# A change to a kernel

A Trainium2 kernel in Tile. Each change is traced through the code before it is run; then its result is given, and at the end why.

## The inputs

The reference program's inputs, by name, type and shape:

~~~text
x: float32 [2, 512, 64, 64]
L0_conv_W_q: float32 [512, 512]
L0_conv_b_q: float32 [512]
L0_conv_W_kv: float32 [512, 1024]
L0_conv_b_kv: float32 [1024]
L0_conv_temperature: float32 [8, 1, 1]
L0_conv_query_embedding: float32 [8, 1, 64]
L0_conv_learnable_tokens: float32 [8, 64, 9]
L0_conv_learnable_bias: float32 [8, 1, 9]
L0_conv_W_sr: float32 [512, 512]
L0_conv_b_sr: float32 [512]
L0_conv_ln_g: float32 [512]
L0_conv_ln_b: float32 [512]
L0_conv_W_proj: float32 [512, 512]
L0_conv_b_proj: float32 [512]
L1_conv_w_q: float32 [512, 512]
L1_conv_w_off1: float32 [64]
L1_conv_b_off1: float32 [64]
L1_conv_w_off2: float32 [2, 64]
L1_conv_w_kv: float32 [1024, 512]
L1_conv_w_out: float32 [512, 512]
L1_conv_b_out: float32 [512]
L2_conv_w1: float32 [32, 512]
L2_conv_b1: float32 [32]
L2_conv_w2: float32 [512, 32]
L2_conv_b2: float32 [512]
L3_conv_Wq: float32 [512, 512]
L3_conv_Wk: float32 [512, 512]
L3_conv_Wv: float32 [512, 512]
L3_conv_Wo: float32 [512, 512]
L3_conv_proj: float32 [256, 64]
~~~

## The kernel

This version passes the check below. Parts that the changes do not touch are left out, as marked.

~~~python
from contextlib import ExitStack
from itertools import chain, cycle, islice
import concourse.bass as bass
import concourse.tile as tile
from concourse import mybir
from concourse._compat import with_exitstack
F32 = mybir.dt.float32
I32 = mybir.dt.int32
AF = mybir.ActivationFunctionType
ALU = mybir.AluOpType
AX = mybir.AxisListType
PSUM = bass.MemoryType.PSUM
P = 128
C = 512
KC = C // P
W = 64
N = W * W
TB = 512
NB = N // TB
NT = TB // P
# ... lines 21 to 25 left out
(C_ID, C_GRP, C_MEAN, C_ONE, C_E2, C_TAP, C_Y, C_X, C_MH, C_ROW, C_TAPW, C_E32, C_SR,
# ... lines 27 to 37 left out
def in_turn(*gens):
    gens = list(gens)
    while gens:
        gens = [g for g in gens if next(g, gens) is not gens]
class General:
    risk = None
    def __init__(self, tc, cst, vec):
        self.tc, self.nc = tc, tc.nc
        self.cst, self.vec = cst, vec
        self.ident = cst[:, C_ID:C_ID + P]
# ... lines 48 to 52 left out
    def group_stats(self, X, sp, pp, mv=None):
        nc = self.nc
        if mv is None:
# ... lines 56 to 61 left out
        ps = pp.tile([P, TB], F32, name="mm")
# ... lines 63 to 69 left out
        ps = pp.tile([P, TB], F32, name="mm")
# ... lines 71 to 73 left out
        nc.gpsimd.tensor_tensor(rstd, var, self.mhalf[:, :KC], ALU.pow)
# ... lines 75 to 78 left out
    def shift_bias(self, dst, w, nmean, pp, add=None):
        nc = self.nc
        oc_n = dst.shape[1]
        ps = pp.tile([P, TB], F32, name="mm")
# ... lines 83 to 86 left out
        if add is None:
# ... lines 88 to 92 left out
        ps = pp.tile([P, TB], F32, name="mm")
# ... lines 94 to 97 left out
    def project(self, ps, w, X, blk):
        for kc in range(KC):
            self.nc.tensor.matmul(ps, w[:, kc, :], X[:, kc, blk * TB:(blk + 1) * TB],
                                  start=(kc == 0), stop=(kc == KC - 1))
    def head_norm(self, out, raw, sq, sp, pp):
        nc = self.nc
        n = raw.free_size() // P
        ps = pp.tile([P, TB], F32, name="mm")
# ... lines 106 to 110 left out
        nc.gpsimd.tensor_tensor(rn[:, :2 * n], rn[:, :2 * n], self.mhalf[:, :2 * n], ALU.pow)
        re = sp.tile([P, 2 * NT, HD], F32, name="hn_re", bufs=1)
        nc.vector.tensor_copy(re[:, :2 * n], bcast(rn[:, :2 * n], 2, HD))
        ps = pp.tile([P, TB], F32, name="mm")
        for t in range(n):
            nc.tensor.transpose(ps[:, t * P:(t + 1) * P],
                                re[:, 2 * t:2 * t + 2].rearrange("p h c -> p (h c)"), self.ident)
# ... lines 118 to 127 left out
    def weighted(self, psO, prob, vals, h, sp, pp):
        nc = self.nc
        pTs = []
        for k2 in range(2):
            pT = sp.tile([P, TB], F32, name="pT", bufs=2)
            pTs.append(pT)
            ps = pp.tile([P, TB], F32, name="mm")
            for t in range(NT):
                nc.tensor.transpose(ps[:, t * P:(t + 1) * P], prob[:, t, k2 * P:(k2 + 1) * P],
                                    self.ident)
            if k2:
                nc.vector.tensor_copy(pT, ps)
            else:
                nc.scalar.copy(pT, ps)
# ... lines 142 to 144 left out
    def layer0(self, X, Y, sp_scale, tokT, d):
        tc, nc, vec = self.tc, self.nc, self.vec
        with tc.tile_pool(name="l0", bufs=1) as sp:
            xs = sp.tile([P, KC, NK], F32, name="xs")
            with tc.tile_pool(name="l0a", bufs=1) as wp, \
# ... lines 150 to 152 left out
                nmean, rstd, _ = self.group_stats(X, sp, pp)
                self.pooled_tokens(X, xs, w, nmean, rstd, wp, pp)
            with tc.tile_pool(name="l0b", bufs=2) as wp, \
# ... lines 156 to 165 left out
                for i, (_, attend) in enumerate(steps):
                    ahead = [steps[i + 1][0]()] if i + 1 < len(steps) else []
                    in_turn(attend(), *ahead)
# ... lines 169 to 184 left out
    def pooled_tokens(self, X, xs, w, nmean, rstd, wp, pp):
# ... lines 186 to 189 left out
        for blk in range(NB):
            for oc in range(KC):
                ps = pp.tile([P, TB], F32, name="mm")
                self.project(ps, w[:, :, oc * P:(oc + 1) * P], X, blk)
# ... lines 194 to 202 left out
        ps = pp.tile([P, TB], F32, name="mm")
# ... lines 204 to 209 left out
        ps = pp.tile([P, TB], F32, name="mm")
# ... lines 211 to 216 left out
        nc.gpsimd.tensor_tensor(rs, rs, self.mhalf[:, :2], ALU.pow)
        ps = pp.tile([P, TB], F32, name="mm")
        for t in range(2):
            nc.tensor.matmul(ps[:, t * P:(t + 1) * P], rs[:, t:t + 1].to_broadcast([P, P]),
                             self.ident, start=True, stop=True)
# ... lines 222 to 225 left out
    def local_chunk(self, X, Y, cc, xs, nmean, rstd, sp_scale, tokT, taps, d, wp, pps, pp, ppo):
# ... lines 227 to 229 left out
        def setup():
            w3 = wp.tile([P, 3, KC, P], F32, name="w3")
            for i, src in enumerate((d["W_q"][:, c0:c0 + P], d["W_kv"][:, c0:c0 + P],
# ... lines 233 to 258 left out
            for t in range(2):
                nc.tensor.transpose(ps[:, t * P:(t + 1) * P], vraw[:, t * P:(t + 1) * P],
                                    self.ident)
# ... lines 262 to 276 left out
        def projected(i, blk):
            ps = pp.tile([P, TB], F32, name="mm")
            self.project(ps, own["w3"][:, i], X, blk)
# ... lines 280 to 284 left out
        def keys(blk):
            kx = wp.tile([P, 10, W + 2], F32, name="kx", bufs=3)
            vx = wp.tile([P, 10, W + 2], F32, name="vx", bufs=3)
            halo[blk] = kx, vx
# ... lines 289 to 291 left out
            self.project(ps, own["w3"][:, 2], X, blk)
# ... lines 293 to 295 left out
            self.head_norm(kx[:, 1:9, 1:W + 1], raw, sq, wp, pp)
            for i, t in enumerate((kx, vx)):
# ... lines 298 to 307 left out
        def prepare(blk):
# ... lines 309 to 313 left out
            kx = halo[blk][0]
# ... lines 315 to 328 left out
            for k in range(9):
                dy, dx = divmod(k, 3)
                pr = wp.tile([P, TB], F32, name="prod", bufs=3)
                nc.vector.tensor_tensor(
                    pr.rearrange("p (y x) -> p y x", x=W),
                    qs.rearrange("p (y x) -> p y x", x=W),
                    kx[:, dy:dy + 8, dx:dx + W], ALU.mult)
# ... lines 336 to 340 left out
            nc.scalar.copy(loc, ps[:18, :])
            ps = pp.tile([P, TB], F32, name="mm")
            for t in range(NT):
                nc.tensor.transpose(ps[:, t * 18:(t + 1) * 18], loc[:, t * P:(t + 1) * P],
                                    self.ident[:18, :18])
            locT = wp.tile([P, NT, 18], F32, name="locT")
            nc.scalar.copy(locT, ps[:, :NT * 18].rearrange("p (t k) -> p t k", k=18))
            made[blk] = qs, lt, locT
            yield
        def attend(blk):
            qs, lt, locT = made.pop(blk)
# ... lines 352 to 379 left out
            for t in range(NT):
                nc.tensor.transpose(ps[:18, t * P:(t + 1) * P], locT[:, t, :], self.ident)
# ... lines 382 to 399 left out
    def layer1(self, X, Y, d):
# ... lines 401 to 405 left out
        with tc.tile_pool(name="l1", bufs=1) as sp:
# ... lines 407 to 411 left out
            with tc.tile_pool(name="l1f", bufs=1) as fp:
                feats = fp.tile([P, KC, NK], F32, name="feats")
                with tc.tile_pool(name="l1a", bufs=1) as wp, \
# ... lines 415 to 418 left out
                    nmean, rstd, _ = self.group_stats(X, sp, pp)
# ... lines 420 to 423 left out
                with tc.tile_pool(name="l1q", bufs=4, space=PSUM) as pp:
# ... lines 425 to 431 left out
                    for t in range(2):
# ... lines 433 to 436 left out
                        nc.scalar.copy(vals[:, t, :], ps)
            nc.vector.tensor_scalar(bq, bq, HD ** -0.5, None, ALU.mult)
            with tc.tile_pool(name="l1b", bufs=2) as wp, \
# ... lines 440 to 442 left out
                for blk in range(NB):
                    att = wp.tile([P, KC, TB], F32, name="att")
                    for cc in range(KC):
                        ps = pp.tile([P, TB], F32, name="mm")
                        self.project(ps, wq[:, :, cc * P:(cc + 1) * P], X, blk)
# ... lines 448 to 466 left out
                        nc.scalar.copy(att[:, cc, :], psO)
                    self.add_projected(X, wo, att, blk, pp, vec[:, V_BOUT:V_BOUT + KC])
    def add_projected(self, X, w, att, blk, pp, bias=None):
        nc = self.nc
        for oc in range(KC):
# ... lines 472 to 476 left out
            if bias is None:
# ... lines 478 to 557 left out
        ps = pp.tile([P, TB], F32, name="mm")
# ... lines 559 to 563 left out
        ps = pp.tile([P, TB], F32, name="mm")
# ... lines 565 to 593 left out
    def spread_max(self, out, in_, axis):
# ... lines 595 to 602 left out
        nc.scalar.copy(e_out, e_in)
    def pool_chunk(self, X, Y, cc, c0, d0, wts, sp, ppa):
# ... lines 605 to 609 left out
        for j in range(1, 7):
# ... lines 611 to 624 left out
            nc.vector.tensor_scalar(dg, self.ident, wts[:, j, cc:cc + 1], None, ALU.mult)
            p2 = Y[:, 2 + j % 2, :]
            for b in range(NB):
                if j == 1:
                    acc = ppa.tile([P, TB], F32, name="acc")
                    accs.append(acc)
# ... lines 631 to 635 left out
    def layer3(self, X, Y, d, dst, after_keys):
        tc, nc, vec = self.tc, self.nc, self.vec
        load = lambda w, name: nc.sync.dma_start(w, d[name].rearrange("(kc p) o -> p kc o", p=P))
        with tc.tile_pool(name="l3", bufs=1) as sp:
# ... lines 640 to 646 left out
            with tc.tile_pool(name="l3w", bufs=2) as ww:
# ... lines 648 to 651 left out
                with tc.tile_pool(name="l3a", bufs=1) as wp:
                    diag = wp.tile([P, N // P, NH], F32, name="diag")
                    with tc.tile_pool(name="l3p", bufs=2, space=PSUM) as pps, \
                            tc.tile_pool(name="l3q", bufs=4, space=PSUM) as pp:
                        nmean, rstd, _ = self.group_stats(X, sp, pp)
# ... lines 657 to 670 left out
    def feature_keys(self, X, Y, wk, nmean, rstd, proj, e2h, diag, wp, pps, pp):
# ... lines 672 to 676 left out
        for blk in range(NB):
            for cc in range(KC):
                ps = pp.tile([P, TB], F32, name="mm")
                self.project(ps, wk[:, :, cc * P:(cc + 1) * P], X, blk)
# ... lines 681 to 690 left out
        ps = pp.tile([P, TB], F32, name="mm")
        nc.tensor.transpose(ps[:NH, :P], t8, self.ident)
        m8 = wp.tile([NH, 1], F32, name="m8")
        nc.vector.tensor_reduce(m8, ps[:NH, :P], AX.X, ALU.max)
        ps = pp.tile([P, TB], F32, name="mm")
        nc.tensor.matmul(ps[:, :NH], m8.to_broadcast([NH, P]), self.ident[:NH, :NH], start=True,
# ... lines 697 to 703 left out
        ps = pp.tile([P, TB], F32, name="mm")
# ... lines 705 to 708 left out
    def context(self, X, Y, wv, nmean, rstd, proj, diag, ctxm, ksum, wp, pps, pp):
# ... lines 710 to 741 left out
        for g in range(NH):
            ps = pp.tile([P, TB], F32, name="mm")
            for m in range(2):
                nc.tensor.transpose(ps[:, m * HD:(m + 1) * HD], acc[:HD, g, m * P:(m + 1) * P],
                                    self.ident[:HD, :HD])
            nc.scalar.copy(ctxm[:, :, g, :], ps[:, :P].rearrange("p (m c) -> p m c", m=2))
        for i in range(0, NH, 2):
# ... lines 749 to 752 left out
            nc.scalar.copy(ksum[:, i:i + 2, :], ps.rearrange("p (h m) -> p h m", h=2))
    def feature_queries(self, X, wq, wo, nmean, rstd, proj, e2h, ctxm, ksum, dst, wp, pps, pp, ppo):
# ... lines 755 to 758 left out
        for blk in range(NB):
            att = wp.tile([P, KC, TB], F32, name="att", bufs=1)
            for cc in range(KC):
                ps = pp.tile([P, TB], F32, name="mm")
                self.project(ps, wq[:, :, cc * P:(cc + 1) * P], X, blk)
# ... lines 764 to 788 left out
                nc.scalar.copy(att[:, cc, :], psO)
# ... lines 790 to 811 left out
class Net(General):
# ... lines 813 to 824 left out
        ps = pp.tile([P, TB], F32, name="mm")
# ... lines 826 to 831 left out
    def layer1(self, X, Y, d):
        tc, nc, vec = self.tc, self.nc, self.vec
        with tc.tile_pool(name="l1", bufs=1) as sp:
# ... lines 835 to 840 left out
            with tc.tile_pool(name="l1a", bufs=1) as wp, \
# ... lines 842 to 845 left out
                nmean, rstd, _ = self.group_stats(X, sp, pp, self.mv)
# ... lines 847 to 851 left out
            with tc.tile_pool(name="l1c", bufs=1) as late:
# ... lines 853 to 868 left out
                with tc.tile_pool(name="l1b", bufs=2) as wp, \
# ... lines 870 to 877 left out
                    for i in range(len(steps) + 2):
# ... lines 879 to 882 left out
                        if 1 <= i <= len(steps):
                            blk, cc = steps[i - 1]
                            self.attended(Y[:, cc, blk * TB:(blk + 1) * TB], probs.pop(i - 1),
# ... lines 886 to 895 left out
    def query_and_sample(self, X, Y, wq, bq, ycoord, hatx, feats, top, wp, pp, ppk):
# ... lines 897 to 902 left out
        def query(blk):
            for cc in range(KC):
                ps = pp.tile([P, TB], F32, name="mm")
                self.project(ps, wq[:, :, cc * P:(cc + 1) * P], X, blk)
# ... lines 907 to 911 left out
        for blk in range(NB):
            if blk + 1 < NB:
                query(blk + 1)
            for t in range(blk * NT, (blk + 1) * NT):
# ... lines 916 to 924 left out
                for cc in range(KC):
                    nc.tensor.transpose(ps[:, cc * P:(cc + 1) * P], Y[:, cc, t * P:(t + 1) * P],
                                        self.ident)
                q = wp.tile([P, C], F32, name="q_tok", bufs=2)
                nc.scalar.copy(q, ps)
# ... lines 930 to 938 left out
    def layer2(self, X, Y, d):
        self.ahead = ExitStack()
        self.w3 = self.ahead.enter_context(self.tc.tile_pool(name="l3w", bufs=2))
# ... lines 942 to 949 left out
    def pool_chunk(self, X, Y, cc, c0, d0, wts, sp, ppa):
# ... lines 951 to 955 left out
        def add(w, src, j):
            dg = sp.tile([P, P], F32, name="dg", bufs=3)
            nc.scalar.activation(dg, self.ident, AF.Copy, scale=w)
# ... lines 959 to 982 left out
        sums = sp.tile([P, 2, NB], F32, name="pool_sums", bufs=2)
        shift = sp.tile([P, 1], F32, name="pool_shift", bufs=2)
        for b in range(NB):
            xx = x2[:, b * TB:(b + 1) * TB]
            nc.scalar.activation(xx, accs[b], AF.Identity, bias=d0[:, cc:cc + 1],
                                 accum_out=sums[:, 0, b:b + 1])
            if b == 0:
                nc.scalar.mul(shift, sums[:, 0, 0:1], -1.0 / TB)
            junk = sp.tile([P, TB], F32, name="pool_sq", bufs=2)
            nc.scalar.activation(junk, xx, AF.Square, bias=shift, accum_out=sums[:, 1, b:b + 1])
        total = sp.tile([P, 2], F32, name="pool_total", bufs=2)
        nc.vector.tensor_reduce(total, sums, AX.X, ALU.add)
# ... lines 995 to 1006 left out
        ps = pp.tile([P, TB], F32, name="mm")
# ... lines 1008 to 1016 left out
    def exponentials(self, q, keys, wp, pp):
        nc = self.nc
        prob = [[wp.tile([P, TB], F32, name="prob", bufs=8) for _ in range(2)] for _ in range(2)]
        for j in range(2):
            pS = [pp.tile([P, TB], F32, name="mm") for _ in range(2)]
# ... lines 1022 to 1026 left out
        total = [wp.tile([P, TB], F32, name="total", bufs=4) for _ in range(2)]
# ... lines 1028 to 1045 left out
    def layer3(self, X, Y, d, dst, after_keys):
        tc, nc, vec = self.tc, self.nc, self.vec
        with tc.tile_pool(name="l3", bufs=1) as sp:
# ... lines 1049 to 1056 left out
            ends = sp.tile([P, 2, P], F32, name="ends")
            row2 = sp.tile([P, P], F32, name="row2")
            nc.sync.dma_start(row2, d["row2"])
            with tc.tile_pool(name="l3b", bufs=2) as wp:
                queries = Queries(self, X, proj, e2h, ctxm, ksum, ends, wp)
# ... lines 1062 to 1067 left out
                with tc.tile_pool(name="l3f", bufs=1) as fp, \
# ... lines 1069 to 1072 left out
        self.ahead.close()
    def projected_squares(self, X, w, bias, blk, out, sqs, wp, pp):
        nc = self.nc
        for cc in range(KC):
            ps = pp.tile([P, TB], F32, name="mm")
            self.project(ps, w[:, :, cc * P:(cc + 1) * P], X, blk)
# ... lines 1079 to 1082 left out
            sqs.append(sq)
            yield
    def half_norm_columns(self, sqs, e2h, wp, pp):
        nc = self.nc
        ps = pp.tile([P, TB], F32, name="mm")
        for cc in range(KC):
            nc.tensor.matmul(ps[32 * cc:32 * cc + 32, :], e2h, sqs[cc], start=True, stop=True)
        rows = sqs[0]
        nc.scalar.copy(rows, ps)
        yield
        ps = pp.tile([P, TB], F32, name="mm")
        for t in range(NT):
            nc.tensor.transpose(ps[:, t * P:(t + 1) * P], rows[:, t * P:(t + 1) * P], self.ident)
        yield ps.rearrange("p (t c r) -> p t c r", t=NT, r=32)[:, :, :, :2]
        yield
    def token_scores(self, k, proj, pp):
        nc = self.nc
        pS = [[], []]
        for i in range(2):
            for h in range(2):
                pS[h].append(pp.tile([P, 2, NK], F32, name="mm"))
# ... lines 1104 to 1110 left out
    def key_context(self, X, Y, d, nmean, rstd, mv, row2, queries, kp, wp, pp):
# ... lines 1112 to 1126 left out
        def prepare(blk):
# ... lines 1128 to 1133 left out
            norms = self.half_norm_columns(sqs, e2h, wp, pp)
            for t in range(NT):
                if t:
                    cols = next(norms)
# ... lines 1138 to 1152 left out
        def contract(blk):
            ks, ed, va = made.pop(blk)
            kf = {}
            for cc in range(KC):
                pS = self.token_scores(ks[:, cc], proj, pp)
                for h in range(2):
# ... lines 1159 to 1173 left out
                    else:
                        for part in halves:
                            nc.gpsimd.tensor_tensor(a, a, part, ALU.add)
# ... lines 1177 to 1193 left out
    def contexts(self, top, acc, asum, vmean, row2, queries, kp, pp):
# ... lines 1195 to 1197 left out
        ps = pp.tile([P, TB], F32, name="mm")
        nc.tensor.transpose(ps[:NH, :P], t8, self.ident)
# ... lines 1200 to 1202 left out
        ps = pp.tile([P, TB], F32, name="mm")
        nc.tensor.matmul(ps[:, :NH], m8.to_broadcast([NH, P]), self.ident[:NH, :NH], start=True,
# ... lines 1205 to 1213 left out
        for j in range(2):
            ps = pp.tile([P, TB], F32, name="mm")
            for cc in range(KC):
                nc.tensor.transpose(ps[:, cc * P:(cc + 1) * P], acc[:, cc, j * P:(j + 1) * P],
                                    self.ident)
# ... lines 1219 to 1228 left out
        ends = queries.ends
        for i, src in enumerate((ctxm, bcast(ksum, 3, HD))):
# ... lines 1231 to 1234 left out
            for cc in range(KC):
                lo = 32 * cc if i else 32 * ((cc + 1) % KC)
                q = slice(lo, lo + 32)
                mine = self.cst[q, C_ROW:C_ROW + P] if i else row2[q, :]
                nc.vector.scalar_tensor_tensor(ends[q, i, :], ps[q, cc * P:(cc + 1) * P], 1e-4,
                                               mine, ALU.mult, ALU.mult)
        yield
    def risky(self, sp, limit):
        nc = self.nc
        with self.tc.tile_pool(name="risk", bufs=1, space=PSUM) as pp:
# ... lines 1245 to 1247 left out
            nc.tensor.transpose(ps[:1, :P], top, self.ident)
# ... lines 1249 to 1253 left out
class Queries:
    def __init__(self, net, X, proj, e2h, ctxm, ksum, ends, wp):
        self.net, self.nc, self.X, self.proj, self.e2h = net, net.nc, X, proj, e2h
        self.ctxm, self.ksum, self.ends, self.wp = ctxm, ksum, ends, wp
# ... lines 1258 to 1260 left out
        self.wide = new([P, NT, P], "wide")
        self.nc.gpsimd.memset(self.wide, 0.0)
# ... lines 1263 to 1278 left out
    def prepare(self, blk, pp):
        nc, net, tops, lost, wide = self.nc, self.net, self.tops, self.lost, self.wide
        qs, sqs = self.wp.tile([P, KC, TB], F32, name="k"), []
        ts = slice(blk * NT, (blk + 1) * NT)
        for _ in net.projected_squares(self.X, self.wq, self.bq, blk, qs, sqs, self.wp, pp):
# ... lines 1284 to 1292 left out
        norms = net.half_norm_columns(sqs, self.e2h, self.wp, pp)
        next(norms)
        yield
        cols = next(norms)
# ... lines 1297 to 1299 left out
        w = wide.rearrange("p t (c r) -> p t c r", r=32)
        nc.scalar.activation(w[:, :, :, :2], src, AF.Exp)
        nc.scalar.copy(w[:, :, 1:, 2:4], w[:, :, :3, :2])
        nc.scalar.copy(w[:, :, 0, 2:4], w[:, :, 3, :2])
        yield
        ps = pp.tile([P, TB], F32, name="mm")
        for t in range(NT):
            nc.tensor.transpose(ps[:, t * P:(t + 1) * P], wide[:, t, :], net.ident)
        rows = self.wp.tile([P, TB], F32, name="lost_rows")
        nc.scalar.copy(rows, ps)
        self.made[blk] = qs, rows
        yield
    def attend(self, blk, ratio, dst, fp, pp, ppo, ppd):
        nc, X, ends, ctxm, ksum = self.nc, self.X, self.ends, self.ctxm, self.ksum
        qs, rows = self.made.pop(blk)
        made_f, sums = {}, {}
        for i in range(KC + 1):
            if i < KC:
                made_f[i] = f = self.features(qs[:, i], fp, pp)
                sums[i] = [fp.tile([P, TB], F32, name="qf_sum", bufs=2) for h in range(2)]
                for h, t in enumerate(sums[i]):
# ... lines 1321 to 1324 left out
            if i:
                cc = i - 1
                f = made_f.pop(cc)
# ... lines 1328 to 1330 left out
                for ch in heads:
                    for i2, ps in ((1, psD), (0, psO)):
                        lo = 32 * cc if i2 else 32 * ((cc + 1) % KC)
                        nc.tensor.matmul(ps[ch, :], ends[lo:lo + 4, i2, ch], rows[lo:lo + 4, :],
                                         start=True, stop=False)
                for j in range(2):
                    for h, ch in enumerate(heads):
                        nc.tensor.matmul(psO[ch, :], ctxm[:, j, 2 * cc + h, :], f[h][j],
                                         start=False, stop=(j == 1))
                for h, ch in enumerate(heads):
                    g = 2 * cc + h
                    nc.tensor.matmul(psD[ch, :], ksum[:, 0, g:g + 1].to_broadcast([P, HD]),
                                     sums[cc][h], start=False, stop=True)
# ... lines 1344 to 1355 left out
    def features(self, q, wp, pp):
        nc, proj = self.nc, self.proj
        f = [[wp.tile([P, TB], F32, name="qf", bufs=8) for _ in range(2)] for _ in range(2)]
        for j in range(2):
            pS = [pp.tile([P, TB], F32, name="mm") for _ in range(2)]
# ... lines 1361 to 1367 left out
class Lent:
    def __init__(self, ap):
        self.ap, self.at = ap, 0
    def take(self, shape):
# ... lines 1372 to 1378 left out
        return a.rearrange(f"p ({' '.join(names)}) -> p {' '.join(names)}",
                           **dict(zip(names, shape[1:])))
    def ring(self, shape, n):
        return cycle([self.take(shape) for _ in range(n)]).__next__
class Local:
    UT = 2 * TB
    UY = UT // W
    UN = N // UT
    def __init__(self, net, X, Y, sp_scale, d, wp, yp, pp, ppt, pps):
        self.net, self.nc, self.vec, self.cst = net, net.nc, net.vec, net.cst
        self.X, self.sp_scale, self.d = X, sp_scale, d
        self.wp, self.pp, self.ppt, self.pps = wp, pp, ppt, pps
# ... lines 1391 to 1396 left out
        self.kx, self.vx = (whole.take([P, R, R]) for _ in range(2))
# ... lines 1398 to 1401 left out
        self.prods = [whole.take([P, self.UT])] + [new([P, self.UT], f"prod{i}") for i in range(2)]
        self.tok = whole.take([P, KC, 32])
        late = new([P, 12 * TB + 3 * TB], "late")
        part = Lent(late)
        self.prob = part.ring([P, TB], 4)
        self.att = part.ring([P, self.UT], 2)
        self.els = part.ring([P, TB], 2)
        self.recips = part.ring([P, TB], 2)
        self.lts = part.ring([P, TB], 3)
        self.first = Lent(late[:, :12 * TB])
        self.gelus = Lent(late[:, 12 * TB:]).ring([P, TB], 3)
        self.raw_w = [w.rearrange("p (kc o) -> p kc o", kc=KC)
                      for w in (weighed, flat[:, 6144:8192])]
        self.w_sr = qs[:, :KC * C].rearrange("p (kc o) -> p kc o", kc=KC)
        self.fold = flat[:, :6144].rearrange("p (i kc o) -> p i kc o", i=3, kc=KC)
        self.kp = new([P, KC, NK], "kp")
        self.vp = new([P, 2, C], "vp")
        self.qn = new([P, self.UT], "qn")
        self.w3 = new([P, 3, KC, P], "w3")
        self.sq = [new([P, TB], f"sq{i}") for i in range(4)]
        self.tapb = new([P, 9, P], "tapb")
        self.half = new([P, 32], "mhalf32")
        self.wide = new([P, NT, P], "wide")
        self.qb = new([P, KC], "qe_scaled")
        self.bias = {i: new([P, KC], "b_" + i) for i in "qkv"}
        self.raw = {"k": self.kraw, "q": self.qn}
        self.w, self.lt, self.el, self.out = {}, {}, {}, {}
        load = lambda w, src: nc.sync.dma_start(w, src.rearrange("(kc p) o -> p kc o", p=P))
        load(self.w_sr, d["W_sr"])
        for i, src in enumerate((d["W_q"], d["W_kv"][:, :C], d["W_kv"][:, C:])):
            load(self.fold[:, i], src)
        for i in range(2):
            load(self.raw_w[i], d["W_kv"][:, i * C:(i + 1) * C])
        nc.sync.dma_start(self.tapb, d["tapb"])
        nc.sync.dma_start(self.tok, d["tok32"])
        nc.vector.memset(self.half, -0.5)
        nc.gpsimd.memset(self.wide, 0.0)
        nc.vector.tensor_tensor(self.qb, self.vec[:, V_QE:V_QE + KC], sp_scale, ALU.mult)
    def bank(self):
        return self.pp.tile([P, TB], F32, name="mm")
    def frame(self, t):
        self.nc.gpsimd.memset(t[:, :, 0:W + 2:W + 1], 0.0)
        self.nc.gpsimd.memset(t[:, 0:W + 2:W + 1, 1:W + 1], 0.0)
    def run(self):
        self.nmean, self.rstd, _ = self.net.group_stats(self.X, self.wp, self.pp)
        xs = self.pooled_tokens()
        heads = self.pooled_heads(xs)
        units = KC * self.UN
        unit = lambda u: u if 0 <= u < units else None
        self.pending = []
# ... lines 1452 to 1458 stand in the diff
                stages.append(self.weigh(before))
            if ahead is not None:
                stages.append(self.tap_products(ahead))
            if u is not None:
# ... lines 1463 to 1469 stand in the diff
                self.fetch_output()
            if i > units - 3:
                stages.append(self.output(i - units + 2))
            in_turn(*stages)
        in_turn(self.output(KC - 1))
    def pooled_tokens(self):
        net, nc, w = self.net, self.nc, self.w_sr
        xs = self.first.take([P, KC, NK])
        hs = self.first.ring([P, 8, 16], 3)
        net.scale_rows(w, self.rstd)
        bias = self.wp.tile([P, KC], F32, name="b_sr")
        net.shift_bias(bias, w, self.nmean, self.pp, self.vec[:, V_BSR:V_BSR + KC])
        for blk in range(NB):
            for oc in range(KC):
                ps = self.bank()
                net.project(ps, w[:, :, oc * P:(oc + 1) * P], self.X, blk)
                g, h = self.gelus(), hs()
                nc.scalar.activation(g, ps, AF.Gelu, bias=bias[:, oc:oc + 1])
                nc.vector.tensor_reduce(h, g.rearrange("p (y b x) -> p y b x", b=16, x=4),
                                        AX.X, ALU.add)
                dst = xs[:, oc, blk * 32:(blk + 1) * 32]
                nc.vector.tensor_reduce(dst.rearrange("p (a b) -> p a b", b=16),
                                        h.rearrange("p (a y) b -> p a b y", y=4), AX.X, ALU.add)
            if 1 <= blk <= 3:
                i = blk - 1
                w3 = self.fold[:, i]
                net.scale_rows(w3, self.rstd)
                at = (V_BQ, V_BK, V_BK + KC)[i]
                net.shift_bias(self.bias["qkv"[i]], w3, self.nmean, self.pp,
                               self.vec[:, at:at + KC])
                nc.sync.dma_start(self.wd[i], w3)
        self.frame(self.kx)
        return xs
    def pooled_heads(self, xs):
        net, nc, vec, first = self.net, self.nc, self.vec, self.first
        nc.vector.tensor_scalar(xs, xs, 1.0 / 16, None, ALU.mult)
        yield
        ps = self.bank()
        for kc in range(KC):
            nc.tensor.matmul(ps[:, :NK], net.mean, xs[:, kc, :], start=(kc == 0),
                             stop=(kc == KC - 1))
        nc.vector.tensor_tensor(xs, xs, bcast(ps[:, :NK], 1, KC), ALU.subtract)
        sq = first.take([P, KC, NK])
        nc.scalar.activation(sq, xs, AF.Square)
        yield
        yield
        ps = self.bank()
        for t in range(2):
            for kc in range(KC):
                nc.tensor.matmul(ps[:, t:t + 1], sq[:, kc, t * P:(t + 1) * P], net.mean[:, 0:1],
                                 start=(kc == 0), stop=(kc == KC - 1))
        rs = self.wp.tile([P, 2], F32, name="ln_rs")
        nc.vector.tensor_scalar(rs, ps[:, :2], 1e-5, None, ALU.add)
        nc.gpsimd.tensor_tensor(rs, rs, net.mhalf[:, :2], ALU.pow)
        yield
        yield
        ps = self.bank()
        for t in range(2):
            nc.tensor.matmul(ps[:, t * P:(t + 1) * P], rs[:, t:t + 1].to_broadcast([P, P]),
                             net.ident, start=True, stop=True)
# ... lines 1530 to 1535 left out
        sums = first.take([P, NK])
        raws = [first.take([P, NK]) for _ in range(KC)]
        sqs = [first.take([P, NK]) for _ in range(KC)]
        yield
        for cc in range(KC):
            bk = vec[:, V_BK + cc:V_BK + cc + 1]
            ps = self.bank()
            for kc in range(KC):
                nc.tensor.matmul(ps[:, :NK], self.raw_w[0][:, kc, cc * P:(cc + 1) * P],
                                 xs[:, kc, :], start=(kc == 0), stop=(kc == KC - 1))
            nc.scalar.activation(raws[cc], ps[:, :NK], AF.Identity, bias=bk)
            nc.scalar.activation(sqs[cc], ps[:, :NK], AF.Square, bias=bk)
            yield
        ps = self.bank()
        for cc in range(KC):
            nc.tensor.matmul(ps[32 * cc:32 * cc + 32, :NK], self.cst[:, C_E32:C_E32 + 32], sqs[cc],
                             start=True, stop=True)
        nc.scalar.copy(sums, ps[:, :NK])
        yield
        for t in range(2):
            ps = self.bank()
            for kc in range(KC):
                nc.tensor.matmul(ps, xs[:, kc, t * P:(t + 1) * P], self.raw_w[1][:, kc, :],
                                 start=(kc == 0), stop=False)
            nc.tensor.matmul(ps, net.one[0:1, :], bv, start=False, stop=True)
            nc.vector.tensor_copy(self.vp[:, t, :], ps)
            yield
        ps = self.bank()
        for t in range(2):
            nc.tensor.transpose(ps[:, t * P:(t + 1) * P], sums[:, t * P:(t + 1) * P], net.ident)
        n = self.wp.tile([P, 2, KC, 2], F32, name="kp_norms")
        nc.vector.tensor_scalar(
            n, ps[:, :NK].rearrange("p (t c r) -> p t c r", t=2, c=KC)[:, :, :, :2], 1e-24, None,
            ALU.max)
        rn = first.take([P, 2, KC, 32])
        nc.vector.memset(rn, 0.0)
        nc.gpsimd.tensor_tensor(rn[:, :, :, :2], n, self.half[:, :16].rearrange(
            "p (t c h) -> p t c h", t=2, c=KC), ALU.pow)
        yield
        yield
        ps = self.bank()
        for t in range(2):
            nc.tensor.transpose(ps[:, t * P:(t + 1) * P], rn[:, t].rearrange("p c r -> p (c r)"),
                                net.ident)
        nc.scalar.copy(sums, ps[:, :NK])
        yield
        for cc in range(KC):
            ps = self.bank()
            nc.tensor.matmul(ps[:, :NK], self.cst[32 * cc:32 * cc + 2, C_ROW:C_ROW + P],
                             sums[32 * cc:32 * cc + 2, :], start=True, stop=True)
            nc.vector.tensor_tensor(self.kp[:, cc, :], raws[cc], ps[:, :NK], ALU.mult)
        net.local_bound(self.sp_scale, self.wp, self.pp)
        self.frame(self.vx)
        yield
    def fetch_output(self):
        for kc in range(KC):
            self.nc.sync.dma_start(self.sq[kc], self.d["W_proj"][kc * P:(kc + 1) * P, :])
        self.pb = self.kp[:, :2, :].rearrange("p c n -> p (c n)")
        self.nc.sync.dma_start(self.pb, self.d["pb_rows"])
    def output(self, c4):
        nc, net = self.nc, self.net
        units = KC * self.UN
        toks = ([self.prods[0], self.prods[1], self.prods[2], self.qs[(units - 2) % 3]] if c4 % 2
                else [self.kraw, self.qn,
                      self.w3[:, :2].rearrange("p i k o -> p (i k o)"), self.qs[(units - 3) % 3]])
        for kc in range(KC):
            nc.sync.dma_start(toks[kc], self.yd[:, kc, c4 * 1024:(c4 + 1) * 1024])
        xx = self.X[:, c4].rearrange("p (r t) -> p r t", r=8)
        st = self.wp.tile([P, NB, 6], F32, name="gn_st", bufs=2)
        if c4 < KC - 1:
            yield
            yield
        for r in range(0, 8, 2):
            banks = [self.bank() for _ in range(2)]
            for kc in range(KC):
                for i, ps in enumerate(banks):
                    nc.tensor.matmul(ps, toks[kc].rearrange("p (i r) -> p r i", r=8)[:, r + i, :],
                                     self.sq[kc], start=(kc == 0), stop=(kc == KC - 1))
                if kc % 2:
                    yield
            for i, ps in enumerate(banks):
                nc.gpsimd.tensor_tensor(xx[:, r + i], xx[:, r + i], self.pb, ALU.add)
                nc.vector.tensor_tensor(xx[:, r + i], xx[:, r + i], ps, ALU.add)
                nc.vector.bn_stats(st[:, r + i, :], xx[:, r + i])
        nc.vector.bn_aggr(net.mv[:, c4, :], st.rearrange("p b s -> p (b s)"))
        yield
    def fetch(self, which, cc):
        i = "qkv".index(which)
        self.w[which] = self.w3[:, (1, 0, 2)[i]]
        self.nc.sync.dma_start(self.w[which], self.wd[i, :, :, cc * P:(cc + 1) * P])
    def last(self, u):
        return u % self.UN == self.UN - 1 and u < (KC - 1) * self.UN
    def projected(self, which, blk):
# ... lines 1629 to 1635 stand in the diff
                return
            b = self.bias[which][:, u // self.UN:][:, :1]
            ps = self.projected(which, u % self.UN * 2 + j)
            part = self.raw[which][:, j * TB:(j + 1) * TB]
            nc.scalar.activation(part, ps, AF.Identity, bias=b)
            sq = self.sq[len(streams)]
            nc.scalar.activation(sq, ps, AF.Square, bias=b)
            streams.append((which, u, j, part, sq))
# ... lines 1644 to 1727 stand in the diff
        ps = self.bank()
        for j in range(2):
            for g in range(2):
                q = 2 * j + g
                nc.tensor.matmul(ps[32 * q:32 * q + 32, :], self.tok[:, cc, :],
                                 qn[:, j * TB:(j + 1) * TB], start=True, stop=True)
        lt = self.lts()
        nc.scalar.activation(lt, ps, AF.Identity, bias=self.vec[:, V_LBR + cc:V_LBR + cc + 1])
        self.lt[u] = lt
        nc.scalar.activation(self.qs[u % 3], qn, AF.Identity, bias=self.qb[:, cc:cc + 1],
                             scale=self.sp_scale[:, cc:cc + 1])
    def value(self, u, j):
        ps = self.projected("v", u % self.UN * 2 + j)
        y = 1 + u % self.UN * self.UY + j * self.UY // 2
        self.nc.scalar.activation(self.vx[:, y:y + self.UY // 2, 1:W + 1],
                                  ps.rearrange("p (y x) -> p y x", x=W), AF.Identity,
                                  bias=self.bias["v"][:, u // self.UN:][:, :1])
    def tap_products(self, u):
        qs = self.pps.tile([P, self.UT], F32, name="qs")
        for j in range(2):
            part = slice(j * TB, (j + 1) * TB)
            self.nc.scalar.copy(qs[:, part], self.qs[u % 3][:, part])
        qs = qs.rearrange("p (y x) -> p y x", x=W)
        y = u % self.UN * self.UY
        for k in range(9):
            dy, dx = divmod(k, 3)
            self.nc.vector.tensor_tensor(
                self.prods[k % 3].rearrange("p (y x) -> p y x", x=W), qs,
                self.kx[:, y + dy:y + dy + self.UY, dx:dx + W], ALU.mult)
            yield
    def tap_sums(self, u):
        nc = self.nc
        ps = self.ppt.tile([P, TB], F32, name="tap")
        def sums(k):
            for j in range(2):
                q = 2 * j + k % 2
                nc.tensor.matmul(ps[32 * q:32 * q + 32, :],
                                 self.cst[:, C_TAPW + 8 - k:C_TAPW + 40 - k],
                                 self.prods[k % 3][:, j * TB:(j + 1) * TB], start=(k < 2),
                                 stop=(k > 6))
        yield
        yield
        for k in range(0, 8, 2):
            sums(k)
            sums(k + 1)
            yield
            if k < 6:
                yield
        sums(8)
        el = self.els()
        nc.scalar.activation(el, ps, AF.Exp)
        self.el[u] = el
        yield
    def attend(self, u):
        nc = self.nc
        cc = u // self.UN
        qs, el = self.qs[u % 3], self.el[u]
        out = self.att()
        prob, R = {}, []
        self.out[u] = out, R
        heads = [slice(h * HD, (h + 1) * HD) for h in range(2)]
        def exponentials(j, k2):
            pS = [self.bank() for _ in range(2)]
            for h, c in enumerate(heads):
                nc.tensor.matmul(pS[h], self.kp[c, cc, k2 * P:(k2 + 1) * P],
                                 qs[c, j * TB:(j + 1) * TB], start=True, stop=True)
            prob[j, k2] = [self.prob() for _ in range(2)]
            for h in range(2):
                nc.scalar.activation(prob[j, k2][h], pS[h], AF.Exp)
        def values(j):
            psO = self.bank()
            for k2 in range(2):
                for h, c in enumerate(heads):
                    nc.tensor.matmul(psO[c, :], self.vp[:, k2, cc * P + h * HD:][:, :HD],
                                     prob[j, k2][h], start=(k2 == 0), stop=(k2 == 1))
            nc.scalar.copy(out[:, j * TB:(j + 1) * TB], psO)
            for h in range(2):
                nc.gpsimd.tensor_tensor(prob[j, 1][h], prob[j, 0][h], prob[j, 1][h], ALU.add)
        def sums(j):
            psD = self.bank()
            for h, c in enumerate(heads):
                nc.tensor.matmul(psD[c, :], self.net.one[:, :HD], prob[j, 1][h], start=True,
                                 stop=False)
            b = slice(j * HD, (j + 1) * HD)
            for h, c in enumerate(heads):
                nc.tensor.matmul(psD[c, :], self.cst[b, C_SD + h * HD:C_SD + (h + 1) * HD],
                                 el[b, :], start=False, stop=True)
            return psD
        def ends(j, psD):
            r = self.recips()
            for i in range(2):
                part = slice(i * TB // 2, (i + 1) * TB // 2)
                nc.vector.reciprocal(r[:, part], psD[:, part])
            o = out[:, j * TB:(j + 1) * TB]
            nc.gpsimd.tensor_tensor(o, o, r, ALU.mult)
            R.append(r)
        exponentials(0, 0)
        yield
        exponentials(0, 1)
        yield
        values(0)
# ... lines 1829 to 1844 stand in the diff
        cc, y0 = u // self.UN, u % self.UN * self.UY
        out, R = self.out.pop(u)
        el, lt = self.el.pop(u), self.lt.pop(u)
        yield
        ps = self.bank()
        for j in range(2):
            for g in range(2):
                q = 2 * j + g
                nc.tensor.matmul(ps[32 * q:32 * q + 32, :], self.cst[:, C_SR:C_SR + 32], R[j],
                                 start=True, stop=True)
        nc.vector.tensor_tensor(el, el, ps, ALU.mult)
        nc.vector.tensor_tensor(el, el, lt, ALU.add)
        yield
        for k in range(0, 9, 2):
            banks = {}
            for kk in range(k, min(k + 2, 9)):
                for j in range(2):
                    q = 2 * j + kk % 2
                    banks[kk, j] = ps = self.bank()
                    nc.tensor.matmul(ps, self.tapb[32 * q:32 * q + 18, kk, :],
                                     el[32 * q:32 * q + 18, :], start=True, stop=True)
            for (kk, j), ps in banks.items():
                dy, dx = divmod(kk, 3)
                dst = self.weighed[kk % 2]
                y = y0 + dy + j * self.UY // 2
                nc.vector.tensor_tensor(
                    dst[:, j * TB:(j + 1) * TB].rearrange("p (y x) -> p y x", x=W),
                    self.vx[:, y:y + self.UY // 2, dx:dx + W],
                    ps.rearrange("p (y x) -> p y x", x=W), ALU.mult)
                o = out[:, j * TB:(j + 1) * TB]
                nc.gpsimd.tensor_tensor(o, o, dst[:, j * TB:(j + 1) * TB], ALU.add)
            yield
            if k < 6:
                yield
        lo = u % self.UN * self.UT
        nc.sync.dma_start(self.yd[:, cc, lo:lo + self.UT], out)
        yield
@with_exitstack
def tile_net(ctx: ExitStack, tc: tile.TileContext, d, out, layers=4, batches=2, limit=LIMIT):
    nc = tc.nc
    cp = ctx.enter_context(tc.tile_pool(name="const", bufs=1))
    cst = cp.tile([P, C_N], F32, name="cst")
    nc.sync.dma_start(cst, d["cst"])
    vec = cp.tile([P, V_N], F32, name="vec")
    nc.sync.dma_start(vec, d["vec"])
    tokT = cp.tile([P, KC, 18], F32, name="tokT")
    nc.sync.dma_start(tokT, d["tok"])
    sp_scale = General(tc, cst, vec).softplus(cp)
    net = Net(tc, cst, vec)
    net.mv = cp.tile([P, KC, 2], F32, name="channels_mv")
    net.risk, net.risks = cp.tile([P, RISKS], F32, name="risk"), 0
# ... lines 1896 to 1924 left out
def arrays_of(i):
# ... lines 1926 to 1928 left out
    cst = np.zeros((P, C_N), f)
# ... lines 1930 to 1939 left out
    cst[:, C_ROW:C_ROW + P] = p[:, None] % 32 == p[None, :] // HD
    cst[:HD, C_TAPW + 8] = 1
    cst[HD:, C_TAPW + 17] = 1
    cst[:, C_E32:C_E32 + 2] = p[:, None] // HD == np.arange(2)
# ... lines 1944 to 2008 left out
~~~

## The check

Each version is built for the chip and then run in the instruction-level simulator with its race detector on. The run must end, and the outputs must be finite and agree with the reference within bounds. A version can fail by a data race, a semaphore race, a deadlock, NaN or inf, wrong values, a read of memory that it has not written, or a refusal by the build. The simulator fills memory that was never written with NaN and refuses most reads of bytes that still belong to an earlier tile. Tile gives a tile its slot at its first write; tiles of one tag take their slots in the order in which the code first writes them, while other ready work may be reordered; a deadlock over slots is found when the kernel is built.

## Change 1, to the kernel above

~~~diff
--- before.py
+++ after.py
@@ -1452,7 +1452,7 @@
         for i in "qkv":
             self.fetch(i, 0)
         for i in range(-4, units + 1):
-            k, q, v, ahead, u, before = (unit(i + n) for n in (4, 3, 1, 1, 0, -1))
+            k, q, ahead, u, before = (unit(i + n) for n in (4, 3, 1, 0, -1))
             streams = []
             stages = [self.norms(streams)]
             if before is not None:
@@ -1463,7 +1463,7 @@
                 stages.append(self.attend(u))
             if ahead is not None:
                 stages.append(self.tap_sums(ahead))
-            stages.append(self.projections(k, q, u, v, streams))
+            stages.append(self.projections(k, q, ahead, streams))
             if i < -2:
                 stages.append(islice(heads, 12 if i == -4 else None))
             if i == units - 3:
@@ -1629,7 +1629,7 @@
         ps = self.bank()
         self.net.project(ps, self.w[which], self.X, blk)
         return ps
-    def projections(self, uk, uq, uv, uv_next, streams):
+    def projections(self, uk, uq, uv, streams):
         nc = self.nc
         def project(u, which, j):
             if u is None:
@@ -1644,84 +1644,64 @@
             if j and self.last(u):
                 self.fetch(which, u // self.UN + 1)
         last = KC * self.UN - 1
-        yield
-        if uv is not None and uv < last - 1:
-            self.value(uv, 1)
-            if self.last(uv):
-                self.fetch("v", uv // self.UN + 1)
-        yield
-        if uv == last - 2:
-            for u in (last - 1, last):
-                for j in range(2):
-                    self.value(u, j)
-                    yield
-            return
-        project(uk, "k", 0)
-        yield
-        project(uk, "k", 1)
-        yield
-        project(uq, "q", 0)
-        yield
-        project(uq, "q", 1)
-        yield
-        yield
-        yield
-        yield
-        if uv_next is not None and uv_next < last - 1:
-            self.value(uv_next, 0)
-        yield
+        values = [(uv, 0), (uv, 1)] if uv is not None and uv < last - 1 else []
+        if uv == last - 1:
+            values = [(u, j) for u in (uv, last) for j in range(2)]
+        for step in range(10):
+            if step >= 6:
+                project((uk, uq)[step // 2 - 3], "kq"[step // 2 - 3], step % 2)
+            if step % 3 == 0 and values:
+                u, j = values.pop(0)
+                self.value(u, j)
+                if j and self.last(u):
+                    self.fetch("v", u // self.UN + 1)
+            yield
     def norms(self, streams):
         nc, wp = self.nc, self.wp
-        before = self.pending
-        if before:
-            ps = self.bank()
-            for t in range(NT):
-                nc.tensor.transpose(ps[:, t * P:(t + 1) * P], self.wide[:, t, :], self.net.ident)
-            rows = wp.tile([P, TB], F32, name="n_rows")
-            nc.scalar.copy(rows, ps)
-        yield
-        if before:
-            banks = [self.bank() for _ in before]
-            for s, ps in enumerate(banks):
-                nc.tensor.matmul(ps, self.cst[32 * s:32 * s + 2, C_ROW:C_ROW + P],
-                                 rows[32 * s:32 * s + 2, :], start=True, stop=True)
-            for (which, u, j, part, _), ps in zip(before, banks):
-                out = part
-                if which == "k":
-                    y = 1 + u % self.UN * self.UY + j * self.UY // 2
-                    out = self.kx[:, y:y + self.UY // 2, 1:W + 1]
-                    part, ps = (a.rearrange("p (y x) -> p y x", x=W) for a in (part, ps))
-                nc.vector.tensor_tensor(out, part, ps, ALU.mult)
-        yield
-        if before and before[-1][0] == "q":
+        before, self.pending = self.pending, streams
+        if not before:
+            return
+        yield
+        ps = self.bank()
+        for s in range(4):
+            nc.tensor.matmul(ps[32 * s:32 * s + 32, :], self.cst[:, C_E32:C_E32 + 32],
+                             before[s % len(before)][4], start=True, stop=True)
+        rows = wp.tile([P, TB], F32, name="n_rows")
+        nc.scalar.copy(rows, ps)
+        yield
+        ps = self.bank()
+        for t in range(NT):
+            nc.tensor.transpose(ps[:, t * P:(t + 1) * P], rows[:, t * P:(t + 1) * P],
+                                self.net.ident)
+        n = wp.tile([P, NT, 4, 2], F32, name="norms")
+        nc.vector.tensor_scalar(n, ps.rearrange("p (t s r) -> p t s r", t=NT, s=4)[:, :, :, :2],
+                                1e-24, None, ALU.max)
+        yield
+        nc.gpsimd.tensor_tensor(
+            self.wide.rearrange("p t (s r) -> p t s r", s=4)[:, :, :, :2], n,
+            self.half.rearrange("p (t s h) -> p t s h", t=NT, s=4), ALU.pow)
+        yield
+        yield
+        ps = self.bank()
+        for t in range(NT):
+            nc.tensor.transpose(ps[:, t * P:(t + 1) * P], self.wide[:, t, :], self.net.ident)
+        rows = wp.tile([P, TB], F32, name="n_rows")
+        nc.scalar.copy(rows, ps)
+        yield
+        banks = [self.bank() for _ in before]
+        for s, ps in enumerate(banks):
+            nc.tensor.matmul(ps, self.cst[32 * s:32 * s + 2, C_ROW:C_ROW + P],
+                             rows[32 * s:32 * s + 2, :], start=True, stop=True)
+        for (which, u, j, part, _), ps in zip(before, banks):
+            out = part
+            if which == "k":
+                y = 1 + u % self.UN * self.UY + j * self.UY // 2
+                out = self.kx[:, y:y + self.UY // 2, 1:W + 1]
+                part, ps = (a.rearrange("p (y x) -> p y x", x=W) for a in (part, ps))
+            nc.vector.tensor_tensor(out, part, ps, ALU.mult)
+        yield
+        if before[-1][0] == "q":
             self.learned(before[-1][1])
-        yield
-        yield
-        yield
-        yield
-        if streams:
-            ps = self.bank()
-            for s in range(4):
-                nc.tensor.matmul(ps[32 * s:32 * s + 32, :], self.cst[:, C_E32:C_E32 + 32],
-                                 streams[s % len(streams)][4], start=True, stop=True)
-            rows = wp.tile([P, TB], F32, name="n_rows")
-            nc.scalar.copy(rows, ps)
-        yield
-        if streams:
-            ps = self.bank()
-            for t in range(NT):
-                nc.tensor.transpose(ps[:, t * P:(t + 1) * P], rows[:, t * P:(t + 1) * P],
-                                    self.net.ident)
-        yield
-        if streams:
-            n = wp.tile([P, NT, 4, 2], F32, name="norms")
-            nc.vector.tensor_scalar(
-                n, ps.rearrange("p (t s r) -> p t s r", t=NT, s=4)[:, :, :, :2], 1e-24, None,
-                ALU.max)
-            nc.gpsimd.tensor_tensor(
-                self.wide.rearrange("p t (s r) -> p t s r", s=4)[:, :, :, :2], n,
-                self.half.rearrange("p (t s h) -> p t s h", t=NT, s=4), ALU.pow)
-        self.pending = streams
         yield
     def learned(self, u):
         nc, cc, qn = self.nc, u // self.UN, self.raw["q"]
@@ -1829,16 +1809,13 @@
         yield
         exponentials(1, 0)
         yield
-        n = sums(0)
+        ends(0, sums(0))
         exponentials(1, 1)
         yield
-        ends(0, n)
         values(1)
         yield
         yield
-        n = sums(1)
-        yield
-        ends(1, n)
+        ends(1, sums(1))
         yield
     def weigh(self, u):
         nc = self.nc
~~~

### Trace

1. The diff, in order.
 - Run loop: `v` is dropped from the unpacked units, and `projections` now gets `k, q, ahead, streams`.
 - `projections`: a ten-step loop. It touches `kraw`, `qn`, `self.sq[0..3]`, `vx`, `w3` and tag "mm".
 - `norms`: it takes last iteration's streams instead of finishing this iteration's. It touches `sq`, "n_rows", "norms", `wide`, `kx`, `qn` and "mm".
 - `attend`: `sums` and `ends` are joined in one step. It touches "mm", `recips`, `prob` and `out`.

2. Constants: `UT` = 1024, `UN` = 4, `UY` = 16, so units = 16, last = 15 and i runs from -4 to 16. `in_turn` advances each generator once per round in list order, so `norms` goes first and `projections` after `attend` and `tap_sums`.

3. Rounds of the new `norms`: 1 sums `before[s % len(before)][4]`; 2 transposes and clamps with `1e-24`; 3 does the power; 5 transposes `wide`; 6 multiplies into `kx` or `qn`; 7 calls `learned`. `projections` writes k halves in rounds 6 and 7, and q halves in 8 and 9.

4. Do the new projections overwrite raw data still needed? Both halves of `kraw` are read in round 6 by `norms`, ahead of `project` in that round. `learned` reads `qn` in round 7, and q is rewritten from round 8. `sq[0]` is rewritten in round 6, after its read in round 1. Within one ordinary iteration, program order is right.

5. First trips. At i=-4 pending is `[]`, `norms` returns, and k0 is projected. At i=-3 the two streams of k0 are normalised (`s % 2` repeats them), and the last is "k", so no `learned`. At i=-2 k1 and q0 are normalised and `learned(0)` runs. At i=-1 `tap_products(0)` reads `qs[0]` and `kx` rows 0 to 17: row 0 is frame, rows 1 to 16 are k0, row 17 is k1. All were written.

6. Middle trip, i=4: `norms` writes k7 into `kx` rows 49 to 64 while `tap_products(5)` reads rows 16 to 33. At i=5, k8 goes to rows 1 to 16 while unit 6 reads rows 32 to 49. The written unit is always two row groups away, so nothing live is lost. `learned` at i writes `qs[(i+2)%3]`, while `attend` reads `i%3` and taps read `(i+1)%3`.

7. `lts` has three slots: `learned(i+2)` takes the slot of unit i-1, which `weigh` reads in round 1. The write comes in round 7, so that order stands.

8. Are values early enough, and not too early? At iteration i both halves of unit i+1 go into `vx`, while `weigh(i-1)` reads rows `16m` to `16m+17`. For i=5, m=0: reads 0 to 17, writes 33 to 48. For i=7, m=2: reads 32 to 49, writes 1 to 16. At i=13 units 14 and 15 fill rows 33 to 64 in rounds 0, 3, 6 and 9, while `weigh(12)` reads 0 to 17. The v weights are refetched after units 3, 7 and 11. No row is clobbered.

9. `attend`: `exponentials(1, 1)` reuses `prob` slots 2 and 3, and `sums(0)` reads them before it in program order. `recips` is rewritten from round 4, after `weigh` used the old pair in round 1. `psD` is read in the round that fills it, so "mm" banks are held for less time. The moved reads keep their producers.

10. Deferring the read of `sq` by one iteration raises the question of who else writes it. The lines are `if i == units - 3:` and then `self.fetch_output()`, which does `dma_start(self.sq[kc], self.d["W_proj"][...])` for kc 0 to 3. That call is made while the stages are being listed, before `in_turn(*stages)`.

11. Last trips by hand. At i=12: k = unit(16) = None and q = unit(15), so rounds 8 and 9 append `("q", 15, 0, part, sq[0])` and `("q", 15, 1, part, sq[1])`. Nothing in iteration 12 consumes them, since `norms` works on the streams of i=11. At i=13, equal to units - 3, `fetch_output` first loads all four `sq` tiles with W_proj. Only then does `norms` start with `before` = those two streams, and round 1 multiplies `C_E32` with `sq[0]` and `sq[1]`.

12. Does Tile protect the old contents? It tracks dependencies in the order traced. The DMA waits for the earlier square writes, and the matmul waits for the DMA. That makes an ordered sequence with no race, and the matmul reads W_proj. The removed block summed `streams` inside iteration 12, which is what had kept `sq` free at i=13.

13. Follow the numbers. The row for each token becomes a signed sum of 64 W_proj weights in one column instead of a sum of squares. Where it is negative or zero, the clamp gives 1e-24, and `ALU.pow` with -0.5 gives about 1e12. `qn` of unit 15 is multiplied by that, and `learned(15)` carries it into `qs[0]`. At i=14 the taps and at i=15 `attend(15)` take `AF.Exp` of scores near 1e12, with 256 keys of either sign per token. Positive scores give inf in `prob`; `psD` is inf, its reciprocal 0, and `out` becomes inf times 0, a NaN.

14. Would the sums ever be all positive? The W_proj values are not among the printed lines; a weight matrix of mixed sign makes many column sums negative. With only positive sums, none of them near zero, the result would be finite and wrong.

15. Forecast: the certain fault is the overwritten squares of unit 15, on every schedule, since program order itself is wrong. No build limit or slot cycle appears first in the printed lines. The overflow through the clamp should show as inf or NaN before any comparison of values; plainly wrong numbers are the second possibility.

Verdict before the run: it produces NaN or inf (chance of passing: 3 in 100).

### Result

The version produced NaN or inf.

~~~text
NonfiniteError: dt.float32@tap_4305_set:[[512, 128], [1, 512]]_acted has 4450 nonfinite elements, 6.7901611328125%
~~~

## Trying a fix

Steps 10 to 13 found this fault; the `tap` bank of `tap_sums`, through its `AF.Exp`, gives the 4450 nonfinite elements in `tap_4305`. `fetch_output` must follow the last `sq` read at i = 13 and precede `output(0)` at i = 14, so `units - 2` fits.

~~~diff
--- before.py
+++ after.py
@@ -1467,5 +1467,5 @@
             if i < -2:
                 stages.append(islice(heads, 12 if i == -4 else None))
-            if i == units - 3:
+            if i == units - 2:
                 self.fetch_output()
             if i > units - 3:
~~~

At i = 13 `norms` reads both squares of unit 15 while they are intact, and at i = 14 the four loads are traced before `output(0)` uses them. `pb` still lands on chunks 0 and 1 of `kp`, while `attend` uses chunk 3. No tile, bank or count is added. The remaining risk is a second fault in the late iterations that the NaN hid; the traced buffers show none. Chance of passing: 90 in 100.

The patched version passed the check.

The pass confirms the cause and cures the fault: with `fetch_output` at `units - 2`, the squares of unit 15 are summed at i = 13 before the loads replace them. All of change 1 stays. A call after `in_turn(*stages)` at i = 13 would serve as well. The patched version was not run on a chip.

## Why change 1 failed

Tile keeps the traced order of accesses that conflict, so a read traced after an overwrite gets the new data. The wrong order is in the code itself, so a chip would compute from W_proj too (not run). Before the change, the tail of `norms` summed `streams` in the iteration that made them, so `sq` was free when `fetch_output` ran.

The trace in hindsight. The forecast was right. Step 11 decided it, finding `fetch_output` ahead of `norms` at i = 13; step 10 had found the call outside the stages. Step 13 named the taps at i = 14 but followed the overflow into `prob`; the `tap` in the message points to the earlier `Exp`, and its later chain of inf times 0 to a NaN was not observed. Step 14 rested on W_proj values that are not printed; the overflow fits column sums that are not all positive. The result also settles the doubt in step 15 whether plainly wrong numbers would come first.

To carry over. When a change makes a stage consume a buffer one loop trip later, check every other writer of that buffer through the last trips, including calls that run while the stages are only being listed.
